# A change to a kernel

A Trainium2 kernel in raw Bass. Each change is traced through the code before it is run; then its result is given, and at the end why.

## The inputs

From the reference program:

~~~python
kernel_name = 'mk_adj_ffn_d1_adj_256_64fb1c'
~~~

The reference program's inputs, by name, type and shape:

~~~text
x: float32 [8, 2048, 256]
adj: int32 [8, 2048, 2048]
L0_gnn_W: float32 [512, 256]
L0_gnn_b: float32 [256]
L0_ffn_W_fx: float32 [512, 256]
L0_ffn_b_fx: float32 [512]
L0_ffn_W_x: float32 [512, 256]
L0_ffn_b_x: float32 [512]
L0_ffn_W_slice: float32 [64, 64]
L0_ffn_b_slice: float32 [64]
L0_ffn_temperature: float32 [1, 8, 1, 1]
L0_ffn_hy_in_w: float32 [1168, 512]
L0_ffn_hy_conv_w: float32 [640, 3]
L0_ffn_hy_conv_b: float32 [640]
L0_ffn_hy_dt_bias: float32 [8]
L0_ffn_hy_A_log: float32 [8]
L0_ffn_hy_D: float32 [8]
L0_ffn_hy_fcD_w: float32 [8, 512]
L0_ffn_hy_norm_w: float32 [512]
L0_ffn_hy_out_w: float32 [512, 512]
L0_ffn_out_w: float32 [256, 512]
L0_ffn_out_b: float32 [256]
~~~

## The kernel

This version passes the check below. Parts that the changes do not touch are left out, as marked.

~~~python
from contextlib import ExitStack
import concourse.bass as bass
from concourse import mybir
F32 = mybir.dt.float32
BF16 = mybir.dt.bfloat16
I32 = mybir.dt.int32
U32 = mybir.dt.uint32
ALU = mybir.AluOpType
ACT = mybir.ActivationFunctionType
AX_X = mybir.AxisListType.X
P = 128
B, N, C = 8, 2048, 256
H, HP, G = 8, 64, 64
DI = H * HP
NS = 64
CONV = DI + 2 * NS
K3 = 3
S = 25
GATHERS = S - 1
TILES = N // P
PAIRS = TILES // 2
SEG = 8
NSEG = N // SEG
CAND = S + 1
TOP = 32
ROWS = N + 1
LN_EPS = 1e-5
BIG = 3.0e38
TOTAL = B * TILES
MIX_PAIRS = 5
LAG = TILES + 2 * MIX_PAIRS
CHUNK = 4
CATCH_UP = TOTAL - 6
PER_SLOT = 3
def adj_ffn(nc, x, adj, gnn_w, gnn_b, wfx_t, b_fx, w_x, b_x, wslice_t, b_slice, temperature,
# ... lines 36 to 39 left out
    tables = [nc.dram_tensor(f"normed_table{j}", (ROWS, C), F32, kind="Internal").ap() for j in range(2)]
    x2_rows = nc.dram_tensor("x2_rows", (B * N, C), F32, kind="Internal").ap()
    turned = nc.dram_tensor("turned_weights", (B * N, DI), F32, kind="Internal").ap()
    with ExitStack() as ctx:
        def sb(name, shape, dt=F32):
            return ctx.enter_context(nc.sbuf_tensor("sb_" + name, shape, dt))
        def sem(name):
            return ctx.enter_context(nc.semaphore(name))
        bank = [ctx.enter_context(nc.psum_tensor(f"bank{i}", [P, 512], F32)) for i in range(8)]
# ... lines 49 to 109 left out
        x2_back = sb("x2_back", [P, 2, C])
        stats2 = sb("stats2", [P, 6])
        mv2 = sb("mv2", [P, 2])
        rstd2 = sb("rstd2", [P, 4])
        xn2 = sb("xn2", [P, 2, C])
        xn2_t = sb("xn2_t", [P, 2, P])
        head_neg = sb("head_neg", [P, H])
        norm_sum = sb("norm_sum", [P, 4])
        norm_part = sb("norm_part", [P, 2, 4])
        head_sum = sb("head_sum", [P, H])
        head_rec = sb("head_rec", [P, H])
        expo = sb("expo", [P, DI])
        sw = sb("sw", [P, DI])
        swt_out = sb("swt_out", [P, 2, DI])
        sw_cur = sb("sw_cur", [P, 2, DI])
        out_t = sb("out_t", [P, 2, C])
        ln_x = sb("ln_x", [P, 2, C])
        ln_out = sb("ln_out", [P, 2, C])
        moments1 = sb("moments1", [P, 4])
        rstd1 = sb("rstd1", [P, 4])
        snorm = sb("snorm", [P, 4])
        den = sb("den", [G, H])
        rden = sb("rden", [G, H])
        u = sb("u", [G, DI])
        u_t = sb("u_t", [P, 4, G])
        v3 = conv_bc.rearrange("p (c k) -> p k c", k=K3)
        dt_y = sb("dt_y", [G, G])
        dt_a = sb("dt_a", [G, G])
        dt_l = sb("dt_l", [G, G])
        dt_v = sb("dt_v", [G, G])
        dt_blocks = sb("dt_blocks", [G, P])
        log_decay = sb("log_decay", [G, G])
        decay = sb("decay", [G, G])
        w_mix = sb("w_mix", [P, H, G])
        z_e = sb("z_e", [G, DI])
        z_r = sb("z_r", [G, DI])
        y1 = u
        ss = sb("ss", [G, 1])
        rs = sb("rs", [G, 2])
        yg_t = u_t
        z_e, z_r, yg, ysq = (t[:, :] for t in (z_e, z_r, z_e, z_r))
        ot_pair = sb("ot_pair", [P, 4, P])
        mix = sb("mix", [P, 4, C])
        w_x_raw = mix[:, :, :]
        first_x = gathered[:, 0, 0:TILES * C].rearrange("p (m c) -> p m c", m=TILES)
        first_stats = gathered[:, 1, 0:TILES * 6].rearrange("p (m c) -> p m c", m=TILES)
        first_mv = gathered[:, 1, TILES * 6:TILES * 8].rearrange("p (m c) -> p m c", m=TILES)
        first_rstd = gathered[:, 1, TILES * 8:TILES * 9]
        gathered_flat = gathered[:, :, :].rearrange("p s c -> p (s c)")
        last_sw = gathered_flat[:, 0:TILES * DI].rearrange("p (m c) -> p m c", m=TILES)
        last_x2 = gathered_flat[:, TILES * DI:TILES * (DI + C)].rearrange("p (m c) -> p m c", m=TILES)
        last_landed = [sem(f"last_landed{k}") for k in range(TILES // CHUNK)]
        last_stored = sem("last_stored")
        first_x_landed = [sem(f"first_x_landed{k}") for k in range(TILES // CHUNK)]
        first_table_stored = sem("first_table_stored")
        adj_landed = sem("adj_landed")
        x2_stored = [sem(f"x2_stored{s}") for s in range(2)]
        x2_landed = [sem(f"x2_landed{s}") for s in range(2)]
        swt_stored = [sem(f"swt_stored{s}") for s in range(2)]
        swcur_landed = [sem(f"swcur_landed{s}") for s in range(2)]
        x_landed = [sem(f"x_landed{s}") for s in range(2)]
        xn_landed = [sem(f"xn_landed{s}") for s in range(2)]
        lnx_landed = [sem(f"lnx_landed{s}") for s in range(2)]
        table_stored = [sem(f"table_stored{s}") for s in range(2)]
        zero_rows_stored = sem("zero_rows_stored")
        pick_landed = sem("pick_landed")
        rows_gathered = [sem(f"rows_gathered{s}") for s in range(2)]
        out_stored = [sem(f"out_stored{s}") for s in range(2)]
        weights_landed = sem("weights_landed")
        slices_landed = sem("slices_landed")
        first_var_ready = sem("first_var_ready")
        first_rstd_ready = sem("first_rstd_ready")
        first_normed = sem("first_normed")
        consts_ready = sem("consts_ready")
        const_step = sem("const_step")
        dve_consts = sem("dve_consts")
        setup_psum = sem("setup_psum")
        setup_done = sem("setup_done")
        a_log_capped = sem("a_log_capped")
        neg_a_ready = sem("neg_a_ready")
        adj_used = sem("adj_used")
        indices_ready = sem("indices_ready")
        gather_free = sem("gather_free")
        pick_keyed = sem("pick_keyed")
        key_spread = sem("key_spread")
        selected = sem("selected")
        picks_psum = sem("picks_psum")
        gathers_begun = sem("gathers_begun")
        agg_ready = sem("agg_ready")
        normed_ready = sem("normed_ready")
        h_psum = sem("h_psum")
        h_ready = sem("h_ready")
        gnn_psum = sem("gnn_psum")
        xn_free = sem("xn_free")
        x_free = sem("x_free")
        ln2_var_ready = sem("ln2_var_ready")
        x2_ready = sem("x2_ready")
        xn2_ready = sem("xn2_ready")
        xn2t_psum = sem("xn2t_psum")
        xn2t_ready = sem("xn2t_ready")
        logits_psum = sem("logits_psum")
        max_ready = sem("max_ready")
        masked = sem("masked")
        bits_psum = sem("bits_psum")
        keys_ready = sem("keys_ready")
        norm_used = sem("norm_used")
        exp_ready = sem("exp_ready")
        sw_ready = sem("sw_ready")
        swt_psum = sem("swt_psum")
        swt_kept = sem("swt_kept")
        final_psum = sem("final_psum")
        out_ready = sem("out_ready")
        sums_psum = sem("sums_psum")
        sums_copied = sem("sums_copied")
        slices_psum = sem("slices_psum")
        u_ready = sem("u_ready")
        ut_psum = sem("ut_psum")
        ut_ready = sem("ut_ready")
        v_psum = sem("v_psum")
        zdt_psum = sem("zdt_psum")
        z_used = sem("z_used")
        scanned = sem("scanned")
        xs_copied = sem("xs_copied")
        v3_ready = sem("v3_ready")
        taps_landed = sem("taps_landed")
        softplus_parts = sem("softplus_parts")
        log_decay_ready = sem("log_decay_ready")
        decay_ready = sem("decay_ready")
        conv_psum = sem("conv_psum")
        conv_exp = sem("conv_exp")
        xbc_ready = sem("xbc_ready")
        spread_psum = sem("spread_psum")
        spread_copied = sem("spread_copied")
        gram_psum = sem("gram_psum")
        wmix_ready = sem("wmix_ready")
        y_psum = sem("y_psum")
        ss_ready = sem("ss_ready")
        rs_ready = sem("rs_ready")
        yg_ready = sem("yg_ready")
        ygt_psum = sem("ygt_psum")
        ygt_ready = sem("ygt_ready")
        ot_psum = sem("ot_psum")
        ot_ready = sem("ot_ready")
        mix_psum = sem("mix_psum")
        mix_ready = sem("mix_ready")
        N_WEIGHTS = 19
        N_SLICE_LOADS = 7
        block = ctx.enter_context(nc.Block())
        def exists(m):
            return not isinstance(m, int) or 0 <= m < TOTAL
        def pairs(eng, b, start, pair, *flags):
            if start < PAIRS - 3:
                with eng.Fori(start, PAIRS - 2) as i:
                    pair(b, i, 1, *flags)
            else:
                pair(b, start, 1, *flags)
            pair(b, PAIRS - 2, 2, *flags)
            pair(b, PAIRS - 1, 0, *flags)
        def over_batches(eng, pair):
            pair(0, 0, 1, False, False)
            pairs(eng, 0, 1, pair, False, False)
            for i in range(MIX_PAIRS):
                pair(1, i, 1, False, True)
            pairs(eng, 1, MIX_PAIRS, pair, True, False)
            with eng.Fori(2, B - 1) as b:
                for i in range(MIX_PAIRS):
                    pair(b, i, 1, True, True)
                pairs(eng, b, MIX_PAIRS, pair, True, False)
            for i in range(PAIRS):
                pair(B - 1, i, 0, True, i < MIX_PAIRS)
        def over_batches_by_table(eng, pair):
            pair(0, 0, 1, False, 0)
            pairs(eng, 0, 1, pair, False, 0)
            with eng.Fori(0, MIX_PAIRS) as i:
                pair(1, i, 1, False, 1)
            pairs(eng, 1, MIX_PAIRS, pair, True, 1)
            with eng.Fori(0, (B - 4) // 2) as j:
                for own in range(2):
                    pairs(eng, 2 * j + 2 + own, 0, pair, True, own)
            pairs(eng, B - 2, 0, pair, True, 0)
            with eng.Fori(0, PAIRS - 3) as i:
                pair(B - 1, i, 0, True, 1)
            for i in range(PAIRS - 3, PAIRS):
                pair(B - 1, i, 0, True, 1)
        def to_finish(n, p, s):
            if isinstance(n, int) and n >= CATCH_UP:
                start = CATCH_UP - LAG + PER_SLOT * (n - CATCH_UP)
                return [(m, m % 2, m // 2) for m in range(start, min(start + PER_SLOT, TOTAL - TILES))]
            return [(n - LAG, s, p - LAG // 2)]
        LAST_BANKS = (7, 5, 4, 3)
        def to_normalise(p, s, prepare):
            if prepare == 2:
                return [(slot, p + PAIRS + s) for slot in range(2)]
            return [(s, p + PAIRS)] if prepare else []
        @block.sync
        def _(sp):
            for k in range(TILES // CHUNK):
                rows = slice(k * CHUNK * P, (k + 1) * CHUNK * P)
                sp.dma_start(first_x[:, k * CHUNK:(k + 1) * CHUNK, :], x_rows[rows, :].rearrange("(m p) c -> p m c", p=P)
                             ).then_inc(first_x_landed[k], 16)
            sp.dma_start(adj_t[:, :], adj_rows[0:P, :]).then_inc(adj_landed, 16)
            sp.wait_ge(dve_consts, 1)
            for j in range(2):
                sp.dma_start(tables[j][N:ROWS, :], zeros[:, :]).then_inc(zero_rows_stored, 16)
            sp.dma_start(x_t[:, 0, :], x_rows[0:P, :]).then_inc(x_landed[0], 16)
            def load_adjacency(m):
                sp.wait_ge(adj_used, m)
                sp.dma_start(adj_t[:, :], adj_rows[m * P:(m + 1) * P, :]).then_inc(adj_landed, 16)
            load_adjacency(1)
            for k in range(TILES // CHUNK):
                rows = slice(k * CHUNK * P, (k + 1) * CHUNK * P)
                sp.wait_ge(first_normed, k + 1)
                sp.dma_start(tables[0][rows, :].rearrange("(m p) c -> p m c", p=P), first_x[:, k * CHUNK:(k + 1) * CHUNK, :]
                             ).then_inc(first_table_stored, 16)
            load_adjacency(2)
            sp.dma_start(slice_pair[0:G, 0:G], wslice_t).then_inc(slices_landed, 16)
            sp.dma_start(slice_pair[G:P, G:P], wslice_t).then_inc(slices_landed, 16)
            sp.dma_start(w_x_raw, w_x.rearrange("(m p) c -> p m c", p=P)).then_inc(slices_landed, 16)
            sp.dma_start(rtemp[:, :], temperature.partition_broadcast(P)).then_inc(slices_landed, 16)
            for j in range(2):
                sp.dma_start(b_slice2[0:1, j * G:(j + 1) * G], b_slice).then_inc(slices_landed, 16)
            sp.dma_start(bx_col[:, :], b_x).then_inc(slices_landed, 16)
            chunks = "(m p) c -> p m c"
            for dst, src in (
                (wg[:, :, :], gnn_w.rearrange(chunks, p=P)),
                (wg_b, gnn_b),
                (wfx[:, :, :], wfx_t.rearrange(chunks, p=P)),
                (bfx[:, :], b_fx.partition_broadcast(G)),
                (w_in[:, :, :], in_w_t[:, 0:DI + CONV].rearrange(chunks, p=P)),
                (w_dt[:, :, 0:H], in_w_t[:, DI + CONV:DI + CONV + H].rearrange(chunks, p=P)),
                (w_dt[:, :, 32:32 + H], in_w_t[:, DI + CONV + H:].rearrange(chunks, p=P)),
                (convb, conv_b),
                (dt_b[0:H, :], dt_bias),
                (dt_b[32:32 + H, :], dt_bias),
                (neg_a[0:H, :], a_log),
                (neg_a[32:32 + H, :], a_log),
                (dskip[:, :], d_skip),
                (fcd[:, :, :], fcd_t.rearrange(chunks, p=P)),
                (normw[:, :], norm_w),
                (w_hyout[:, 0:2, :], hyout_t[0:2 * P].rearrange(chunks, p=P)),
                (w_hyout[:, 2:4, :], hyout_t[2 * P:].rearrange(chunks, p=P)),
                (w_out[:, :, :], out_w_t.rearrange(chunks, p=P)),
                (bout, out_b),
            ):
                sp.dma_start(dst, src).then_inc(weights_landed, 16)
            for m in range(3, 6):
                load_adjacency(m)
            sp.wait_ge(first_table_stored, 16 * TILES // CHUNK)
            sp.dma_start(xn_t[:, 0, :], tables[0][0:P, :]).then_inc(xn_landed[0], 16)
            def load_picks(table):
                sp.dma_start(pick_table[:, :, :], table[0:N, :].rearrange("(p m) c -> p m c", m=TILES)
                             ).then_inc(pick_landed, 16)
            load_picks(tables[0])
            def load_to_finish(m, s, loads):
                sp.wait_ge(final_psum, m + 1)
                sp.wait_ge(swt_stored[s], 16 * loads + 16)
                sp.dma_start(sw_cur[:, s, :], turned[bass.ds(m * P, P), :]).then_inc(swcur_landed[s], 16)
                sp.wait_ge(out_ready, m + 1)
                sp.wait_ge(x2_stored[s], 16 * loads + 16)
                sp.dma_start(x2_back[:, s, :], x2_rows[bass.ds(m * P, P), :]).then_inc(x2_landed[s], 16)
            def store_finished(m, s):
                sp.wait_ge(out_ready, m + 3)
                sp.dma_start(out_rows[bass.ds(m * P, P), :], out_t[:, s, :]).then_inc(out_stored[s], 16)
            def pair(b, i, prepare, finish, own):
                p = b * PAIRS + i
                for s in range(2):
                    n = 2 * p + s
                    if exists(n + 1):
                        ends = isinstance(i, int) and i == PAIRS - 1 and s == 1
                        table, row = (tables[1 - own], 0) if ends else (tables[own], (2 * i + s + 1) * P)
                        sp.wait_ge(xn_free, n + 2)
                        sp.wait_ge(table_stored[1 - s], 16 * (p + s + 2))
                        sp.dma_start(xn_t[:, 1 - s, :], table[bass.ds(row, P), :]).then_inc(xn_landed[1 - s], 16)
                    ending = to_finish(n, p, s) if finish else []
                    for j, (m, slot, q) in enumerate(ending):
                        if j >= 2:
                            store_finished(m - 2, slot)
                        load_to_finish(m, slot, q + 1)
                    if exists(n + 1):
                        sp.wait_ge(x_free, n + 1)
                        sp.dma_start(x_t[:, 1 - s, :], x_rows[bass.ds((n + 1) * P, P), :]
                                     ).then_inc(x_landed[1 - s], 16)
                    if isinstance(i, int) and i == PAIRS - 1 and s == 1 and exists(n + 1):
                        for slot in range(2):
                            sp.wait_ge(table_stored[slot], 16 * (PAIRS * (b + 2) + 1))
                        sp.wait_ge(picks_psum, n + 1)
                        load_picks(tables[1 - own])
                    for slot, q in to_normalise(p, s, prepare):
                        sp.wait_ge(normed_ready, 2 * q + slot - 1)
                        sp.dma_start(ln_x[:, slot, :], x_rows[bass.ds((2 * q + slot) * P, P), :]
                                     ).then_inc(lnx_landed[slot], 16)
                    for slot, q in to_normalise(p, s, prepare):
                        row = (2 * i + s if prepare == 1 else 2 * (i + s) + slot) * P
                        sp.wait_ge(normed_ready, 2 * q + slot + 1)
                        sp.dma_start(tables[1 - own][bass.ds(row, P), :], ln_out[:, slot, :]
                                     ).then_inc(table_stored[slot], 16)
                    sp.wait_ge(x2_ready, n + 1)
                    sp.dma_start(x2_rows[bass.ds(n * P, P), :], x2[:, s, :]).then_inc(x2_stored[s], 16)
                    for m, slot, q in ending[-2:]:
                        store_finished(m, slot)
                    if exists(n + 6):
                        sp.wait_ge(adj_used, n + 6)
                        sp.dma_start(adj_t[:, :], adj_rows[bass.ds((n + 6) * P, P), :]).then_inc(adj_landed, 16)
            over_batches_by_table(sp, pair)
            sp.wait_ge(gather_free, TOTAL + 2)
            for s in range(2):
                sp.wait_ge(swt_stored[s], 16 * (TOTAL // 2 + 1))
                sp.wait_ge(x2_stored[s], 16 * (TOTAL // 2 + 1))
            for k in range(TILES // CHUNK):
                rows = slice((TOTAL - TILES + k * CHUNK) * P, (TOTAL - TILES + (k + 1) * CHUNK) * P)
                for dst, src in ((last_sw, turned), (last_x2, x2_rows)):
                    sp.dma_start(dst[:, k * CHUNK:(k + 1) * CHUNK, :], src[rows, :].rearrange("(m p) c -> p m c", p=P)
                                 ).then_inc(last_landed[k], 16)
            for q in range(PAIRS):
                m = TOTAL - TILES + 2 * q
                sp.wait_ge(out_ready, m + 4)
                sp.dma_start(out_rows[m * P:(m + 2) * P, :].rearrange("(m p) c -> p m c", p=P),
                             last_x2[:, 2 * q:2 * q + 2, :]).then_inc(last_stored, 16)
            sp.wait_ge(last_stored, 16 * PAIRS)
            for s in range(2):
                sp.wait_ge(out_stored[s], 16 * ((TOTAL - TILES) // 2 + 1))
                sp.wait_ge(table_stored[s], 16 * (TOTAL // 2 + 1))
            sp.wait_ge(zero_rows_stored, 32)
        @block.gpsimd
        def _(pool):
            steps = [0]
            def stepped(ins):
                steps[0] += 1
                ins.then_inc(const_step, 1)
            def wait_steps():
                pool.wait_ge(const_step, steps[0])
            stepped(pool.memset(ident[:, :], 0.0))
            stepped(pool.memset(shift[:, :, :], 0.0))
            stepped(pool.memset(head_sel[:, :, :], 0.0))
            stepped(pool.memset(head_of_row[:, :], 0.0))
            stepped(pool.memset(ones[:, :], 1.0))
            stepped(pool.memset(ones_col[:, :], 1.0))
            stepped(pool.memset(eps_col[:, :], LN_EPS))
            stepped(pool.memset(dt_blocks[:, :], 0.0))
            stepped(pool.memset(ot_pair[:, :, :], 0.0))
            stepped(pool.memset(w_mix[:, :, :], 0.0))
            stepped(pool.iota(seg_base[:, :], pattern=[[-256, NSEG]], base=256 * NSEG, channel_multiplier=0,
                              allow_small_or_imprecise_dtypes=True))
            stepped(pool.iota(pick_id[:, :], pattern=[[-1, TILES]], base=N, channel_multiplier=-TILES,
                              allow_small_or_imprecise_dtypes=True))
            stepped(pool.iota(bit_index[:, :], pattern=[[1, SEG]], base=0, channel_multiplier=0,
                              allow_small_or_imprecise_dtypes=True))
            stepped(pool.memset(pack[:, :, :], 0.0))
            for e in range(SEG):
                stepped(pool.memset(bit_mask[:, e:e + 1], 1 << (SEG - 1 - e)))
            wait_steps()
            def diagonal(view, base, pattern, fill=1.0):
                stepped(pool.affine_select(out=view, in_=view, compare_op=ALU.not_equal, fill=fill, base=base,
                                           pattern=pattern, channel_multiplier=1))
            diagonal(ident[:, :], 0, [[-1, P]])
            for e in range(SEG):
                diagonal(pack[:, e, :], 0, [[-1, P]], fill=float(1 << (SEG - 1 - e)))
            for k in range(K3):
                diagonal(shift[:, k, 0:G], 2 - k, [[-1, G]])
                diagonal(shift[:, k, G:P], -(G - 3) - k, [[1, G]])
            diagonal(head_sel[0:32, :, 0:G], 0, [[-1, H], [0, G]])
            diagonal(head_of_row[0:32, :], 0, [[-1, H]])
            wait_steps()
            diagonal(head_sel[32:64, :, G:P], 0, [[-1, H], [0, G]])
            diagonal(head_of_row[32:64, :], 0, [[-1, H]])
            wait_steps()
            for h in range(H):
                stepped(pool.tensor_tensor(delta[:, h, :], ident[:, 0:G], ident[:, G:P], ALU.add))
            wait_steps()
            pool.sem_inc(consts_ready, 1)
            pool.wait_ge(zero_rows_stored, 32)
            pool.wait_ge(first_table_stored, 16 * TILES // CHUNK)
            def pair(b, i, prepare, finish, own):
                p = b * PAIRS + i
                for s in range(2):
                    n = 2 * p + s
                    pool.wait_ge(table_stored[0], 16 * (PAIRS * (b + 1) + 1))
                    pool.wait_ge(table_stored[1], 16 * (PAIRS * (b + 1) + 1))
                    pool.wait_ge(gather_free, n + 1)
                    pool.wait_ge(indices_ready, n + 1)
                    pool.sem_inc(gathers_begun, 1)
                    for k in range(GATHERS):
                        pool.indirect_dma_start(
                            out=gathered[:, s, k * C:(k + 1) * C], out_offset=None, in_=tables[own],
                            in_offset=bass.IndirectOffsetOnAxis(ap=indices[:, s, k:k + 1], axis=0),
                        ).then_inc(rows_gathered[s], 16)
            over_batches_by_table(pool, pair)
        @block.vector
        def _(v):
            def make_keys(m):
                v.wait_ge(bits_psum, m + 1)
                v.scalar_tensor_tensor(out=keys[:, :], in0=bank[7][:, C:2 * C], scalar=0.0, in1=seg_base[:, :],
                                       op0=ALU.is_gt, op1=ALU.mult)
                v.drain()
                v.tensor_tensor(keys[:, :], keys[:, :], bank[7][:, C:2 * C], ALU.add).then_inc(keys_ready, 1)
            def top32(rounds, *jobs):
                for r in rounds:
                    v.drain()
                    for best, values, reach in jobs:
                        v.max(best[:, 8 * r:8 * r + 8], values[:, 0:reach[r]])
                    if r < TOP // 8 - 1:
                        v.drain()
                        for best, values, reach in jobs:
                            part = values[:, 0:reach[r]]
                            v.match_replace(part, best[:, 8 * r:8 * r + 8], part, 0.0)
            HALVES = (range(0, TOP // 16), range(TOP // 16, TOP // 8))
            by_segment = (top_keys, keys[:, :], [NSEG] * (TOP // 8))
            by_column = (first, cand[:, :, :].rearrange("p s e -> p (s e)"),
                         [min(8 * (r + 1), CAND) * SEG for r in range(TOP // 8)])
            def unpack_segments():
                v.drain()
                v.tensor_copy(top_int[:, :], top_keys[:, :])
                v.drain()
                v.tensor_scalar(top_base[:, :], top_int[:, :], 5, 0xFFF8, ALU.logical_shift_right, ALU.bitwise_and)
                v.tensor_tensor(cand_bit[:, :, :], top_int[:, 0:CAND].unsqueeze(2).to_broadcast([P, CAND, SEG]),
                                bit_mask[:, :].unsqueeze(1).to_broadcast([P, CAND, SEG]), ALU.bitwise_and)
                v.drain()
                v.tensor_tensor(cand[:, :, :], top_base[:, 0:CAND].unsqueeze(2).to_broadcast([P, CAND, SEG]),
                                bit_index[:, :].unsqueeze(1).to_broadcast([P, CAND, SEG]), ALU.subtract)
                v.drain()
                v.scalar_tensor_tensor(out=cand[:, :, :].rearrange("p s e -> p (s e)"),
                                       in0=cand_bit[:, :, :].rearrange("p s e -> p (s e)"), scalar=0.0,
                                       in1=cand[:, :, :].rearrange("p s e -> p (s e)"),
                                       op0=ALU.is_gt, op1=ALU.mult)
            def table_indices(s):
                v.tensor_scalar(indices[:, s, 0:GATHERS], first[:, 0:GATHERS], -1.0, float(N), ALU.mult, ALU.add
                                ).then_inc(indices_ready, 1)
                v.tensor_copy(pick_key[:, s:s + 1], first[:, GATHERS:S]).then_inc(pick_keyed, 1)
            def select_rows(m):
                v.wait_ge(key_spread, m + 1)
                if not isinstance(m, int) or m > 0:
                    v.wait_ge(picks_psum, m)
                v.tensor_tensor(pick_sel[:, :, :], bank[7][:, 0:P].unsqueeze(1).to_broadcast([P, TILES, P]),
                                pick_id[:, :].unsqueeze(2).to_broadcast([P, TILES, P]), ALU.is_equal
                                ).then_inc(selected, 1)
            def maximum_floor(s):
                v.tensor_scalar(floor[:, s:s + 1], first[:, S:S + 1], 0.0, -BIG, ALU.is_gt, ALU.mult)
            v.memset(zeros[:, :], 0.0)
            v.memset(slice_pair[:, :], 0.0)
            v.memset(w_dt[:, :, :], 0.0)
            v.memset(dt_b[:, :], 0.0)
            v.memset(neg_a[:, :], 0.0)
            v.memset(norm_sum[:, :], 0.0)
            v.drain()
            v.sem_inc(dve_consts, 1)
            v.sem_inc(gather_free, 2)
            v.sem_inc(x_free, 1)
            v.sem_inc(swt_kept, 2)
            v.sem_inc(out_ready, 2)
            v.sem_inc(norm_used, 2)
            for s in range(2):
                v.sem_inc(table_stored[s], 16)
                v.sem_inc(table_stored[s], 16 * PAIRS)
                v.sem_inc(lnx_landed[s], 16 * PAIRS)
                v.sem_inc(swt_stored[s], 16)
                v.sem_inc(x2_stored[s], 16)
                v.sem_inc(out_stored[s], 16)
            v.sem_inc(normed_ready, TILES)
            for m in range(TILES):
                if m % CHUNK == 0:
                    v.wait_ge(first_x_landed[m // CHUNK], 16)
                v.bn_stats(first_stats[:, m, :], first_x[:, m, :])
            v.drain()
            for m in range(TILES):
                last = v.bn_aggr(first_mv[:, m, :], first_stats[:, m, :])
            last.then_inc(first_var_ready, 1)
            v.wait_ge(first_rstd_ready, 1)
            for m in range(TILES):
                last = v.tensor_scalar(first_x[:, m, :], first_x[:, m, :], first_mv[:, m, 0:1], first_rstd[:, m:m + 1],
                                       ALU.subtract, ALU.mult)
                if m % CHUNK == CHUNK - 1:
                    last.then_inc(first_normed, 1)
            v.wait_ge(consts_ready, 1)
            for m in range(4):
# ... lines 584 to 592 left out
            v.wait_ge(slices_landed, 16 * N_SLICE_LOADS)
            v.tensor_scalar(rtemp[:, :], rtemp[:, :], 1e-6, None, ALU.max)
            v.drain()
            v.reciprocal(rtemp[:, :], rtemp[:, :])
# ... lines 597 to 606 left out
            v.wait_ge(weights_landed, 16 * N_WEIGHTS)
            v.tensor_scalar(neg_a[:, :], neg_a[:, :], 88.0, None, ALU.min).then_inc(a_log_capped, 1)
            v.tensor_scalar(bout, bout, 1.0 / H, None, ALU.mult)
            for k in range(4):
                v.tensor_scalar(w_hyout[:, k, :], w_hyout[:, k, :], normw[:, k:k + 1], None, ALU.mult)
            v.wait_ge(neg_a_ready, 1)
            v.tensor_scalar(neg_a[:, :], neg_a[:, :], -1.0, None, ALU.mult)
            v.drain()
            v.sem_inc(setup_done, 1)
            def finish_tile(m, s, q):
                v.wait_ge(x2_landed[s], 16 * (q + 1))
                v.wait_ge(out_stored[s], 16 * (q + 1))
                v.wait_ge(final_psum, m + 3)
                v.tensor_tensor(out_t[:, s, :], x2_back[:, s, :], bank[7][:, 0:C], ALU.add).then_inc(out_ready, 1)
            def head_maxima(m):
                v.wait_ge(logits_psum, m + 1)
                v.tensor_reduce(head_neg[:, :], bank[5][:, :].rearrange("p (h g) -> p h g", h=H), AX_X, ALU.max,
                                negate=True).then_inc(max_ready, 1)
# ... lines 625 to 632 left out
            def add_norm(m, s):
                v.wait_ge(swt_kept, m + 3)
                v.tensor_tensor(norm_sum[:, :], norm_sum[:, :], norm_part[:, s, :], ALU.add).then_inc(norm_used, 1)
            def pair(b, i, prepare, finish, mixing):
                p = b * PAIRS + i
                for s in range(2):
                    n = 2 * p + s
                    v.drain()
                    v.wait_ge(rows_gathered[s], 16 * GATHERS * (p + 1))
                    if exists(n + 2):
                        table_indices(s)
                    v.tensor_reduce(agg_f[:, :], gathered[:, s, :].rearrange("p (k c) -> p c k", k=GATHERS), AX_X, ALU.max
                                    ).then_inc(gather_free, 1)
                    v.drain()
                    v.wait_ge(picks_psum, n + 1)
                    v.scalar_tensor_tensor(out=agg_f[:, :], in0=agg_f[:, :], scalar=floor[:, s:s + 1],
                                           in1=bank[4][:, C:2 * C], op0=ALU.max, op1=ALU.max).then_inc(agg_ready, 1)
                    ending = to_finish(n, p, s) if finish else []
                    for m, slot, q in ending:
                        finish_tile(m, slot, q)
                    if exists(n - 2):
                        add_norm(n - 2, s)
                    if mixing:
                        mix_steps(b, i, s, 0)
                    if exists(n - 1):
                        head_maxima(n - 1)
                    if exists(n + 4):
                        make_keys(n + 4)
                    if exists(n + 2):
                        maximum_floor(s)
                    if exists(n + 4):
                        top32(HALVES[0], by_segment, by_column)
                    elif exists(n + 3):
                        top32(HALVES[0], by_column)
                    if exists(n - 1):
                        slice_weights(n - 1)
                    v.wait_ge(x_landed[s], 16 * (p + 1))
                    v.wait_ge(x2_stored[s], 16 * (p + 1))
                    v.wait_ge(gnn_psum, n + 1)
                    v.scalar_tensor_tensor(out=x2[:, s, :], in0=bank[4][:, 0:C], scalar=0.0, in1=x_t[:, s, :],
                                           op0=ALU.max, op1=ALU.add).then_inc(x2_ready, 1)
                    v.drain()
                    v.bn_stats(stats2[:, :], x2[:, s, :]).then_inc(x_free, 1)
                    v.drain()
                    v.bn_aggr(mv2[:, :], stats2[:, :]).then_inc(ln2_var_ready, 1)
                    if exists(n + 1):
                        select_rows(n + 1)
                    if exists(n + 4):
                        top32(HALVES[1], by_segment, by_column)
                    elif exists(n + 3):
                        top32(HALVES[1], by_column)
                    if mixing:
                        mix_steps(b, i, s, 1)
                    if exists(n + 4):
                        unpack_segments()
                    if mixing:
                        mix_steps(b, i, s, 2)
            def copy_sums(done):
                v.drain()
                v.tensor_copy(snorm[:, :], norm_sum[:, :])
                v.drain()
                v.memset(norm_sum[:, :], 0.0)
                v.wait_ge(sums_psum, done)
                v.tensor_copy(tok_sum[:, 1, :], bank[1][:, :]).then_inc(sums_copied, 1)
            def slice_tokens(done):
                by_head = "p (h c) -> p h c"
                v.wait_ge(slices_psum, done)
                v.tensor_scalar(den[:, :], bank[6][0:G, 0:H], 1e-5, None, ALU.add)
                v.tensor_tensor(u[:, :].rearrange(by_head, h=H), bfx[:, :].rearrange(by_head, h=H),
                                bank[6][0:G, 0:H].unsqueeze(2).to_broadcast([G, H, HP]), ALU.mult)
# ... lines 703 to 708 left out
            def conv_taps(done):
                v.wait_ge(v_psum, done)
                v.wait_ge(taps_landed, 16 * done)
                for k in range(K3):
                    v.tensor_tensor(v3[:, k, 0:DI], bank[2][0:G, :], v3[:, k, 0:DI], ALU.mult)
                    last = v.tensor_tensor(v3[:, k, DI:CONV], bank[6][0:G, 0:2 * NS], v3[:, k, DI:CONV], ALU.mult)
                last.then_inc(v3_ready, 1)
            def decays(done):
                v.wait_ge(softplus_parts, done)
                v.scalar_tensor_tensor(out=dt_v[:, :], in0=dt_y[:, :], scalar=0.0, in1=dt_l[:, :],
                                       op0=ALU.max, op1=ALU.add)
                v.tensor_scalar(z_e, z_e, 1.0, None, ALU.add)
                v.drain()
                v.tensor_copy(dt_blocks[0:32, 0:G], dt_v[0:32, :])
                v.tensor_copy(dt_blocks[32:64, G:P], dt_v[32:64, :])
                v.tensor_scalar(log_decay[:, :], dt_v[:, :], neg_a[:, 0:1], None, ALU.mult)
                v.drain()
                v.memset(log_decay[:, 0:1], -1e30).then_inc(log_decay_ready, 1)
# ... lines 727 to 729 left out
            def conv_silu(done):
                v.wait_ge(conv_exp, done)
                for part, conv in ((slice(DI, CONV), bank[6][:, 0:2 * NS]), (slice(0, DI), prod)):
                    v.tensor_scalar(xbc[:, part], xbc[:, part], 1.0, None, ALU.add)
                    v.drain()
                    v.reciprocal(xbc[:, part], xbc[:, part])
# ... lines 736 to 740 left out
            def scan_decays(done):
                v.wait_ge(spread_psum, done)
                v.tensor_tensor_scan(prod, bank[2][:, :], delta[:, :, :].rearrange("p h t -> p (h t)"),
                                     0.0, ALU.mult, ALU.add).then_inc(scanned, 1)
# ... lines 745 to 770 left out
            def divide_by_root(done):
                v.wait_ge(rs_ready, done)
                v.tensor_scalar(yg, yg, rs[:, 1:2], None, ALU.mult).then_inc(yg_ready, 1)
            def pair_outputs(done):
                v.wait_ge(ot_psum, done)
                ot = bank[2][:, 0:4 * G].rearrange("p (m g) -> p m g", m=4)
                v.tensor_copy(ot_pair[0:G, :, 0:G], ot[0:G])
                v.tensor_copy(ot_pair[G:P, :, G:P], ot[G:P]).then_inc(ot_ready, 1)
            def keep_mix(done):
                v.wait_ge(mix_psum, done)
                v.tensor_copy(mix[:, 2:4, :], bank[6][:, :].rearrange("p (m c) -> p m c", m=2)).then_inc(mix_ready, 1)
# ... lines 782 to 784 left out
            def mix_steps(b, i, s, point):
                for step in steps.get((2 * i + s, point), ()):
                    step(b)
# ... lines 788 to 805 left out
        def _(act):
# ... lines 807 to 816 left out
            def normalise1(m, s, q):
                act.wait_ge(table_stored[s], 16 * (q + 1))
                act.wait_ge(lnx_landed[s], 16 * (q + 1))
                nc.scalar.activation(ln_out[:, s, :], ln_x[:, s, :], ACT.Copy, accum_out=moments1[:, 0:1])
                act.drain()
                nc.scalar.activation(moments1[:, 1:2], moments1[:, 0:1], ACT.Copy, scale=-1.0 / C)
                act.drain()
                nc.scalar.activation(ln_out[:, s, :], ln_x[:, s, :], ACT.Square, bias=moments1[:, 1:2],
                                     accum_out=moments1[:, 2:3])
                act.drain()
# ... lines 827 to 831 left out
                act.drain()
                nc.scalar.activation(ln_out[:, s, :], ln_x[:, s, :], ACT.Identity, scale=rstd1[:, 1:2],
                                     bias=rstd1[:, 3:4]).then_inc(normed_ready, 1)
            def make_mask(m):
                act.wait_ge(adj_landed, 16 * (m + 1))
                if not isinstance(m, int) or m > 0:
                    act.wait_ge(bits_psum, m)
                nc.scalar.activation(mask[:, :, :], adj_t[:, :].rearrange("p (g e) -> p e g", e=SEG), ACT.Sign
# ... lines 840 to 842 left out
            def exponentials(m):
                act.wait_ge(max_ready, m + 1)
                for h in range(H):
                    cols = slice(h * G, (h + 1) * G)
                    last = nc.scalar.activation(expo[:, cols], bank[5][:, cols], ACT.Exp, bias=head_neg[:, h:h + 1],
                                                accum_out=head_sum[:, h:h + 1])
                last.then_inc(exp_ready, 1)
            def keep_turned(m, s, q):
# ... lines 851 to 858 left out
                act.wait_ge(swt_kept, m + 3)
                act.dma_start(turned[bass.ds(m * P, P), :], swt_out[:, s, :]).then_inc(swt_stored[s], 16)
            act.preload_act_table_set("natural_log_exp_and_others")
            act.wait_ge(consts_ready, 1)
# ... lines 863 to 869 left out
            nc.scalar.activation(neg_a[:, :], neg_a[:, :], ACT.Exp).then_inc(neg_a_ready, 1)
            def pair(b, i, prepare, finish, mixing):
                p = b * PAIRS + i
                for s in range(2):
                    n = 2 * p + s
                    act.wait_ge(h_psum, n + 1)
                    nc.scalar.activation(h_t[:, :, :], bank[3][:, :].rearrange("p (m c) -> p m c", m=4), ACT.Copy
                                         ).then_inc(h_ready, 1)
                    if mixing:
                        mix_steps(b, i, s, 0)
                    if exists(n - 1):
                        exponentials(n - 1)
                    if mixing:
                        mix_steps(b, i, s, 1)
                    act.wait_ge(ln2_var_ready, n + 1)
                    normalise(xn2[:, s, :], x2[:, s, :], mv2, rstd2, xn2_ready)
                    act.wait_ge(xn2t_psum, n + 1)
                    nc.scalar.activation(xn2_t[:, :, :], bank[4][:, C:2 * C].rearrange("p (m c) -> p m c", m=2),
                                         ACT.Copy).then_inc(xn2t_ready, 1)
                    if exists(n - 1):
                        keep_turned(n - 1, 1 - s, p - 1 + s)
                    if prepare == 2:
                        for slot, q in to_normalise(p, s, prepare):
                            normalise1(2 * q + slot, slot, q)
                    if exists(n + 5):
                        make_mask(n + 5)
                    if prepare == 1:
                        for slot, q in to_normalise(p, s, prepare):
                            normalise1(2 * q + slot, slot, q)
                    if mixing:
                        mix_steps(b, i, s, 2)
            def copy_sums(done):
                act.wait_ge(sums_psum, done)
                nc.scalar.activation(tok_sum[:, 0, :], bank[0][:, :], ACT.Copy).then_inc(sums_copied, 1)
            def copy_u(done):
                act.wait_ge(slices_psum, done)
                act.dma_start(conv_bc, conv_w.partition_broadcast(G)).then_inc(taps_landed, 16)
                act.wait_ge(ut_psum, done)
                nc.scalar.activation(u_t[:, :, :], bank[6][:, 0:4 * G].rearrange("p (m g) -> p m g", m=4), ACT.Copy
                                     ).then_inc(ut_ready, 1)
# ... lines 910 to 923 left out
            def exp_decays(done):
                act.wait_ge(log_decay_ready, done)
                nc.scalar.activation(decay[:, :], log_decay[:, :], ACT.Exp).then_inc(decay_ready, 1)
            def conv_exps(done):
                act.wait_ge(conv_psum, done)
                nc.scalar.activation(xbc[:, 0:DI], bank[2][:, :], ACT.Exp, scale=-1.0)
                nc.scalar.activation(xbc[:, DI:CONV], bank[6][:, 0:2 * NS], ACT.Exp, scale=-1.0)
                nc.scalar.activation(prod, bank[2][:, :], ACT.Copy).then_inc(conv_exp, 1)
            def copy_bc(done):
                act.wait_ge(spread_psum, done)
                nc.scalar.activation(bc_t, bank[6][0:G, 0:2 * P], ACT.Copy).then_inc(spread_copied, 1)
            def copy_xs(done):
                act.wait_ge(gram_psum, done)
                nc.scalar.activation(xs_t[:, :, :], bank[2][:, 0:4 * G].rearrange("p (m g) -> p m g", m=4), ACT.Copy
                                     ).then_inc(xs_copied, 1)
            def root_mean_square(done):
                act.wait_ge(ss_ready, done)
                nc.scalar.activation(rs[:, 0:1], ss[:, :], ACT.Ln, scale=1.0 / DI, bias=eps_col[0:G, 0:1])
                act.drain()
                nc.scalar.activation(rs[:, 1:2], rs[:, 0:1], ACT.Exp, scale=-0.5).then_inc(rs_ready, 1)
            def copy_yg(done):
                act.wait_ge(ygt_psum, done)
                nc.scalar.activation(yg_t[:, :, :], bank[6][:, 0:4 * G].rearrange("p (m g) -> p m g", m=4), ACT.Copy
                                     ).then_inc(ygt_ready, 1)
            def keep_mix(done):
                act.wait_ge(mix_psum, done)
                nc.scalar.activation(mix[:, 0:2, :], bank[2][:, :].rearrange("p (m c) -> p m c", m=2), ACT.Copy
                                     ).then_inc(mix_ready, 1)
# ... lines 952 to 954 left out
            def mix_steps(b, i, s, point):
                for step in steps.get((2 * i + s, point), ()):
                    step(b)
# ... lines 958 to 966 left out
        def _(pe):
            mm = nc.tensor.matmul
            def open_sums():
                for k in range(2):
                    mm(bank[k][:, :], zeros[0:1, 0:P], zeros[0:1, 0:1].to_broadcast([1, DI]), start=True, stop=False,
                       skip_group_check=True)
            def turn(bank_cols, source, size=P):
                return mm(bank_cols, source, ident[0:size, 0:size], start=True, stop=True)
# ... lines 975 to 981 left out
            def pack_bits(m):
                pe.wait_ge(masked, m + 1)
                if not isinstance(m, int) or m > 0:
                    pe.wait_ge(keys_ready, m)
                for e in range(SEG):
# ... lines 987 to 996 left out
            def spread_keys(m, s):
                pe.wait_ge(pick_keyed, m + 1)
                mm(bank[7][:, 0:P], pick_key[:, s:s + 1].to_broadcast([P, P]), ident[:, :], start=True, stop=True
                   ).then_inc(key_spread, 1)
# ... lines 1001 to 1029 left out
            pick_rows(0, 0)
            def pair(b, i, prepare, finish, mixing):
                p = b * PAIRS + i
                for s in range(2):
                    n = 2 * p + s
                    pe.wait_ge(swt_kept, n + 1)
                    pe.wait_ge(xn_landed[s], 16 * (p + 1))
                    for k in range(2):
                        last = nc.tensor.transpose(bank[3][:, k * P:(k + 1) * P], xn_t[:, s, k * P:(k + 1) * P],
                                                   ident[:, :])
                    last.then_inc(xn_free, 1)
                    ending = to_finish(n, p, s) if finish else []
                    for m, slot, q in ending:
                        pe.wait_ge(keys_ready, n + 4 if exists(n + 4) else TOTAL)
                        pe.wait_ge(out_ready, m + 2)
                        finish_tile(m, slot, q + 1, b - 1 if mixing else b)
                    if mixing:
                        mix_steps(b, i, s, 0)
                    pe.wait_ge(agg_ready, n + 1)
                    for k in range(2):
                        last = nc.tensor.transpose(bank[3][:, (2 + k) * P:(3 + k) * P], agg_f[:, k * P:(k + 1) * P],
                                                   ident[:, :])
                    last.then_inc(h_psum, 1)
                    pe.wait_ge(h_ready, n + 1)
                    for k in range(4):
                        mm(bank[4][:, 0:C], h_t[:, k, :], wg[:, k, :], start=(k == 0), stop=False)
                    mm(bank[4][:, 0:C], ones[64:65, :], wg_b, start=False, stop=True).then_inc(gnn_psum, 1)
                    if exists(n + 1):
                        pe.wait_ge(keys_ready, n + 5 if exists(n + 4) else TOTAL)
                        if finish:
                            pe.wait_ge(out_ready, ending[-1][0] + 3)
                        spread_keys(n + 1, 1 - s)
                    if mixing:
                        mix_steps(b, i, s, 1)
                    if exists(n - 1):
                        add_slices(n - 1, 1 - s)
                    pe.wait_ge(xn2_ready, n + 1)
                    for k in range(2):
                        last = nc.tensor.transpose(bank[4][:, C + k * P:C + (k + 1) * P],
                                                   xn2[:, s, k * P:(k + 1) * P], ident[:, :])
                    last.then_inc(xn2t_psum, 1)
                    pe.wait_ge(xn2t_ready, n + 1)
                    for k in range(2):
                        mm(bank[5][:, :], xn2_t[:, k, :], wlog[:, k, :], start=(k == 0), stop=False)
                    mm(bank[5][:, :], ones[0:1, :], blog, start=False, stop=True).then_inc(logits_psum, 1)
                    if exists(n + 1):
                        pick_rows(n + 1, b + 1 if isinstance(i, int) and i == PAIRS - 1 and s == 1 else b)
                    if finish:
                        pe.wait_ge(out_ready, ending[-1][0] + 3)
                    if exists(n + 5):
                        pack_bits(n + 5)
                    else:
                        pe.wait_ge(keys_ready, TOTAL)
                    if mixing:
                        mix_steps(b, i, s, 2)
            def close_sums(done):
                for k in range(2):
                    last = mm(bank[k][:, :], zeros[0:1, 0:P], zeros[0:1, 0:1].to_broadcast([1, DI]), start=False,
                              stop=True, skip_group_check=True)
                last.then_inc(sums_psum, 1)
            def slice_tokens(done):
                pe.wait_ge(sums_copied, 2 * done)
                if not isinstance(done, int) or done < B:
                    open_sums()
                for h in range(H):
# ... lines 1095 to 1101 left out
            def turn_tokens(done):
                pe.wait_ge(u_ready, done)
                for k in range(4):
                    last = turn(bank[6][:, k * G:(k + 1) * G], u[:, k * P:(k + 1) * P], G)
                last.then_inc(ut_psum, 1)
            def project_xbc(done):
                pe.wait_ge(ut_ready, done)
                for dst, c0, c1 in ((bank[2][0:G, :], DI, 2 * DI), (bank[6][0:G, 0:2 * NS], 2 * DI, DI + CONV)):
                    for k in range(4):
                        last = mm(dst, u_t[:, k, :], w_in[:, k, c0:c1], start=(k == 0), stop=(k == 3))
                last.then_inc(v_psum, 1)
# ... lines 1113 to 1152 left out
            def turn_outputs(done):
                pe.wait_ge(yg_ready, done)
                for k in range(4):
                    last = turn(bank[6][:, k * G:(k + 1) * G], yg[:, k * P:(k + 1) * P], G)
                last.then_inc(ygt_psum, 1)
# ... lines 1158 to 1164 left out
            def make_mix(done):
                pe.wait_ge(ot_ready, done)
                for m in range(4):
                    dst = bank[2 if m < 2 else 6][:, m % 2 * C:(m % 2 + 1) * C]
                    mm(dst, ot_pair[:, m, :], w_out[:, m, :], start=True, stop=False)
                    last = mm(dst, ones[64:65, :], bout, start=False, stop=True)
                last.then_inc(mix_psum, 1)
# ... lines 1172 to 1174 left out
            def mix_steps(b, i, s, point):
                for step in steps.get((2 * i + s, point), ()):
                    step(b)
# ... lines 1178 to 1192 left out
def kernel(x, adj, L0_gnn_W, L0_gnn_b, L0_ffn_W_fx, L0_ffn_b_fx, L0_ffn_W_x, L0_ffn_b_x, L0_ffn_W_slice,
# ... lines 1194 to 1213 left out
    for name, array in arrays.items():
        inputs[f"in_{name}"] = np.ascontiguousarray(array)
        args[name] = nc.dram_tensor(f"in_{name}", array.shape, mybir.dt.from_np(array.dtype),
                                    kind="ExternalInput").ap()
    args["out"] = nc.dram_tensor("out_x", (B, N, C), F32, kind="ExternalOutput").ap()
    adj_ffn(nc, **args)
    run = run_bass_kernel_spmd(nc, [inputs], core_ids=[0])
    return run.results[0]["out_x"]
~~~

## The check

Each version is built for the chip and then run in the instruction-level simulator with its race detector on. The run must end, and the outputs must be finite and agree with the reference within bounds. A version can fail by a data race, a semaphore race, a deadlock, NaN or inf, wrong values, a read of memory that it has not written, or a refusal by the build. The simulator fills memory that was never written with NaN and refuses most reads of bytes that still belong to an earlier tile.

## Change 1, to the kernel above

~~~diff
--- before.py
+++ after.py
@@ -277,11 +277,13 @@
                 pairs(eng, b, MIX_PAIRS, pair, True, False)
             for i in range(PAIRS):
                 pair(B - 1, i, 0, True, i < MIX_PAIRS)
-        def over_batches_by_table(eng, pair):
+        def over_batches_by_table(eng, pair, first_finish=None):
             pair(0, 0, 1, False, 0)
             pairs(eng, 0, 1, pair, False, 0)
             with eng.Fori(0, MIX_PAIRS) as i:
                 pair(1, i, 1, False, 1)
+            if first_finish:
+                first_finish()
             pairs(eng, 1, MIX_PAIRS, pair, True, 1)
             with eng.Fori(0, (B - 4) // 2) as j:
                 for own in range(2):
@@ -367,6 +369,12 @@
                 sp.wait_ge(out_ready, m + 1)
                 sp.wait_ge(x2_stored[s], 16 * loads + 16)
                 sp.dma_start(x2_back[:, s, :], x2_rows[bass.ds(m * P, P), :]).then_inc(x2_landed[s], 16)
+            def store_normed(i, s, p, prepare, own):
+                for slot, q in to_normalise(p, s, prepare):
+                    row = (2 * i + s if prepare == 1 else 2 * (i + s) + slot) * P
+                    sp.wait_ge(normed_ready, 2 * q + slot + 1)
+                    sp.dma_start(tables[1 - own][bass.ds(row, P), :], ln_out[:, slot, :]
+                                 ).then_inc(table_stored[slot], 16)
             def store_finished(m, s):
                 sp.wait_ge(out_ready, m + 3)
                 sp.dma_start(out_rows[bass.ds(m * P, P), :], out_t[:, s, :]).then_inc(out_stored[s], 16)
@@ -381,10 +389,14 @@
                         sp.wait_ge(table_stored[1 - s], 16 * (p + s + 2))
                         sp.dma_start(xn_t[:, 1 - s, :], table[bass.ds(row, P), :]).then_inc(xn_landed[1 - s], 16)
                     ending = to_finish(n, p, s) if finish else []
-                    for j, (m, slot, q) in enumerate(ending):
-                        if j >= 2:
-                            store_finished(m - 2, slot)
-                        load_to_finish(m, slot, q + 1)
+                    if isinstance(n, int) and n >= CATCH_UP:
+                        for j, (m, slot, q) in enumerate(ending):
+                            if j >= 2:
+                                store_finished(m - 2, slot)
+                            if n > CATCH_UP or j > 0:
+                                load_to_finish(m, slot, q + 1)
+                    elif finish:
+                        load_to_finish(n + 1 - LAG, 1 - s, p + s - LAG // 2 + 1)
                     if exists(n + 1):
                         sp.wait_ge(x_free, n + 1)
                         sp.dma_start(x_t[:, 1 - s, :], x_rows[bass.ds((n + 1) * P, P), :]
@@ -398,19 +410,18 @@
                         sp.wait_ge(normed_ready, 2 * q + slot - 1)
                         sp.dma_start(ln_x[:, slot, :], x_rows[bass.ds((2 * q + slot) * P, P), :]
                                      ).then_inc(lnx_landed[slot], 16)
-                    for slot, q in to_normalise(p, s, prepare):
-                        row = (2 * i + s if prepare == 1 else 2 * (i + s) + slot) * P
-                        sp.wait_ge(normed_ready, 2 * q + slot + 1)
-                        sp.dma_start(tables[1 - own][bass.ds(row, P), :], ln_out[:, slot, :]
-                                     ).then_inc(table_stored[slot], 16)
                     sp.wait_ge(x2_ready, n + 1)
                     sp.dma_start(x2_rows[bass.ds(n * P, P), :], x2[:, s, :]).then_inc(x2_stored[s], 16)
                     for m, slot, q in ending[-2:]:
                         store_finished(m, slot)
+                    if prepare == 2:
+                        store_normed(i, s, p, prepare, own)
                     if exists(n + 6):
                         sp.wait_ge(adj_used, n + 6)
                         sp.dma_start(adj_t[:, :], adj_rows[bass.ds((n + 6) * P, P), :]).then_inc(adj_landed, 16)
-            over_batches_by_table(sp, pair)
+                    if prepare == 1:
+                        store_normed(i, s, p, prepare, own)
+            over_batches_by_table(sp, pair, lambda: load_to_finish(0, 0, 1))
             sp.wait_ge(gather_free, TOTAL + 2)
             for s in range(2):
                 sp.wait_ge(swt_stored[s], 16 * (TOTAL // 2 + 1))
~~~

### Trace

1. The hunks, in order.
 - `over_batches_by_table` gains `first_finish`, called between the `Fori(0, MIX_PAIRS)` of batch 1 and `pairs(eng, 1, MIX_PAIRS, ...)`.
 - `store_normed` is a new helper holding the old store of `ln_out` into `tables[1 - own]`; it touches `normed_ready` and `table_stored`.
 - The `load_to_finish` loop: outside the catch-up, iteration n now loads tile n+1-LAG into slot 1-s (`sw_cur`, `x2_back`, `swcur_landed`, `x2_landed`). In the catch-up, the first load at n = CATCH_UP is skipped.
 - The normed store moves after the `x2_rows` store and `store_finished`. It stands before the adjacency load for prepare 2 and after it for prepare 1.
 - The sync call passes `lambda: load_to_finish(0, 0, 1)`.

2. Constants: TILES 16, PAIRS 8, MIX_PAIRS 5, LAG 26, TOTAL 128, CATCH_UP 122. The first finishing pair is (b=1, i=5), so p=13 and n=26. Before the change, n=26 loaded m=0, slot 0, loads 1. Now `first_finish` loads m=0, slot 0, loads 1 just before that pair. The pool call passes nothing, so `if first_finish:` skips there.

3. Is every tile loaded once, in the right slot, with the right count?
 - n=26, s=0: m=1, slot 1, loads 13+0-13+1=1, and q=0 gives 1.
 - n=27, s=1: m=2, slot 0, loads 13+1-13+1=2, and q=1 gives 2.
 - Middle n=64, p=32, s=0: m=39, slot 1, loads 20, and 39//2+1=20.
 - n=121, p=60, s=1: m=96, slot 0, loads 49, and 96//2+1=49.

 This last one is inside `Fori(0, PAIRS - 3)` of batch 7 (n=112..121), where n is no Python int, so it takes the `elif finish` branch as intended. The integer iterations below 122 (such as n=26..31) take it too.

4. The handover at n=122: `to_finish` gives 96, 97, 98. With j=0 the test `n > CATCH_UP or j > 0` is false, and 96 is already loaded. Then 97 is loaded; at j=2 comes `store_finished(96, 0)`, then load 98. At n=123 the list is 99, 100, 101, all loaded. At n=127 the list is [111]. Tiles 0 to 111 are covered with no repeat.

5. Can an early load overwrite a slot still being read? For m=n+1-26, `sp.wait_ge(final_psum, m + 1)` guards `sw_cur` and `sp.wait_ge(out_ready, m + 1)` guards `x2_back`. `v.sem_inc(out_ready, 2)` sets a base of 2, so m+1 means tile m-2, the slot's previous user, is out. The vector consumer waits `final_psum, m + 3` for tile m, which places `final_psum` on the same base; its preset and the body of PE's finish_tile are left out. Both thresholds are the old ones for the same m, so the guard follows the tile, not the position in the loop.

6. Do those waits now block for ever? At iteration n they ask for tile m-2 = n-27, which PE and vector finish in their iteration n-1. Those engines' iteration n-1 needs tile n-27 loaded at sync's iteration n-2, and its `out_t` slot stored at n-3. No dependence on a later sync line appears. For m=0 the thresholds are 1 and 1, below the base of 2.

7. Is the DRAM source written by then? Tile m of `turned` needs `swt_stored[s] >= 16 * loads + 16`, base 16. For m=96 that is 800, base plus 49 stores. Tile m's x2 store was 25 iterations earlier, and its wait has the same form. So the reads remain ordered, merely one iteration sooner.

8. Can two loads share a landing semaphore? The load for m into its slot follows the completion of m-2, whose consumer had already waited `x2_landed[s] >= 16 * (q + 1)`. The full 16 of the earlier transfer had therefore arrived, and increments of two DMAs cannot mix there. The PE-side wait on `swcur_landed` lies in left-out lines.

9. The moved normed store, prepare 1. Scalar in iteration n runs `make_mask(n + 5)` and then `normalise1`. Sync now waits `adj_used, n + 6`, loads adjacency, then waits `normed_ready, 2 * q + slot + 1`. Does this close a circle? The mask for n+5 needs `adj_landed 16*(n+6)`, that is tile n+5, loaded by sync in iteration n-1. The count n+6 of `adj_used` fits mask n+5; the increment itself stands in left-out lines of make_mask. Sync's new order thus agrees with scalar's: mask first, normalise second.

10. Prepare 2 (i=6). Scalar normalises both slots before the mask, and sync's `store_normed` precedes the adjacency load. At s=0, q=p+8; slot 1 waits `table_stored[1] >= 16*(p+9)`, base 16+128=144, so p stores. The last of these is the store at the end of iteration n-1, which needs only scalar's iteration n-1. At s=1, slot 0 needs the store from s=0, which sync issues before that iteration's adjacency wait. A circle does not form.

11. `x2_ready` and `store_finished` are now waited on before `normed_ready`. Vector reaches `x2_ready` from rows_gathered, gnn_psum, x_landed and `x2_stored[s] >= 16*(p+1)`, among others; sync's share of these (xn_t, x_t and earlier x2 stores among it) is issued before this line. `out_ready, m + 3` for tile n-26 comes from vector's `finish_tile`, earlier in the same iteration, with its data loaded at n-1. Neither needs the delayed normed store.

12. Who consumes `table_stored`? Scalar's `normalise1` is settled above. Sync's xn_t load for tile q waits 16*(q+2): base 9 units plus the needed store. In the `ends` case at i=7, slot 0 needs p+3=8b+10 units; the preparing stores all ended at i=6. Pool waits 16*(8(b+1)+1), likewise complete at i=6 of batch b-1. `load_picks` comes at i=7, also behind those stores.

13. Buffers around the later store: `ln_out[:, s]` is rewritten only after `table_stored[s] >= 16*(q+1)`. `ln_x` is reloaded only after `normed_ready >= 2q+slot-1`, meaning the slot's last tile was normalised. Scalar's `table_stored[s]` wait also leaves one store in flight per `table_stored[slot]`. Could stores into `tables[1 - own]` meet old gathers? Scalar normalises after `h_psum, n+1`, which follows `agg_ready` and `rows_gathered` of n; in batch b this puts all of batch b-1's gathers behind it, and the store is only later than before.

14. Names: `store_normed` uses `tables`, `ln_out` and `to_normalise`, all in scope, and receives i, s, p, prepare, own in its parameter order. `ending` is still defined when finish is false, as [].

15. Forecast: a pass. The riskiest new access is the early load into `sw_cur`/`x2_back` slot 1-s, closed by `sp.wait_ge(final_psum, m + 1)` and `sp.wait_ge(out_ready, m + 1)`. The riskiest reordering, adjacency against the normed store, agrees with scalar's order in both prepare modes.

Verdict before the run: it passes the check (chance of passing: 94 in 100).

### Result

The version passed the check. It also gave the right result on a Trainium2 chip.

## Why change 1 passed

A near version failed with a data race:

~~~text
RaceCondition: Single-core race (core 0)
WRITE(sb_sw_cur) without proper synchronization with prior op WRITE(sb_sw_cur) that updates swcur_landed0 to 784, but this WRITE only waited on swcur_landed0 >= 768. Both are SDMA packets (numbered per (queue, engine) ring, over the whole run, in the order their producers registered them): prior is packets on HWDGE queue of SP (qSPDynamicHW) engines 0,1,2,3,4,5,6,7,8,9,10,11,12,13,14,15 (#1048 on engine 0); current is packets on HWDGE queue of SP (qSPDynamicHW) engines 0,1,2,3,4,5,6,7,8,9,10,11,12,13,14,15 (#1055 on engine 0): same ring (engine 0), but no packet from #1048 up to (not including [cut]
[cut]
~~~

From that version to this one:

~~~diff
--- before.py
+++ after.py
@@ -394,6 +394,7 @@
                             if j >= 2:
                                 store_finished(m - 2, slot)
-                            load_to_finish(m, slot, q + 1)
-                    elif finish and (not isinstance(n, int) or n + 1 < CATCH_UP):
+                            if n > CATCH_UP or j > 0:
+                                load_to_finish(m, slot, q + 1)
+                    elif finish:
                         load_to_finish(n + 1 - LAG, 1 - s, p + s - LAG // 2 + 1)
                     if exists(n + 1):
~~~

The weak spot is the handover into the catch-up. Tiles 112 to 121 of the last batch run inside `eng.Fori(0, PAIRS - 3)`, so at tile 121 `n` is not a Python int. The plain `elif finish` therefore loads m = 121 + 1 - 26 = 96 into slot 0 there. At 122 `to_finish` lists 96, 97, 98, and `if n > CATCH_UP or j > 0` skips 96, so each tile is loaded once.

The near version tried to prevent the repeat from the other side, with `not isinstance(n, int) or n + 1 < CATCH_UP`. That test is true for a loop variable, so 96 was loaded at 121 and again by the unconditional `load_to_finish` at 122. The numbers fit: the load of 96 brings `swcur_landed0` to 16 * 49 = 784. The repeat's waits, `final_psum, m + 1` among them, reach only as far as the use of tile 94, which stood on 16 * 48 = 768. The message names the two SP writes of `sb_sw_cur`; that they are the two loads of tile 96 follows from the code.

The deciding rule is in the message: a DMA that writes the same bytes as a prior DMA must be ordered behind that write's completion, here its full increment. The Trainium skill agrees that DMAs on one engine and queue are not ordered.

The trace in hindsight. The forecast was right. Steps 3 and 4 decided it: step 3 noted that `n` is no Python int at 112 to 121, and step 4 that 96 is skipped at 122 because it is already loaded. Step 8 supplies the reason a repeat would matter: each load into a slot must follow the previous landing. Step 15 ranked the early load itself as the riskiest access, closed by `final_psum, m + 1`; the near version kept that wait and still raced. Step 5 (with step 6 using its base) inferred the `final_psum` preset, and step 9 the `adj_used` increment, from left-out lines; steps 7 and 8 also lean on left-out parts of keep_turned and PE's finish_tile. The clean run settles these for this version.

To carry over. When a load is moved one iteration ahead in a loop whose index is sometimes a Python int and sometimes a loop variable, list the loads on both sides of each handover and check that every tile is loaded exactly once; an `isinstance(n, int)` test does not guard the last trip of a `Fori`.
